# A change to a kernel

A Trainium2 kernel in raw Bass. Each change is traced through the code before it is run; then its result is given, and at the end why.

## The inputs

From the reference program:

~~~python
kernel_name = 'mk_early_fusion_embed_d2_tok_img768_r4_c01d93'
~~~

The reference program's inputs, by name, type and shape:

~~~text
x: float32 [16, 3, 112, 112]
x_txt: int32 [16, 77]
mask_BS_i1_0: int32 [16, 77]
L0_tok_W: float32 [192, 3840]
L0_tok_b: float32 [192]
L0_tok_gamma: float32 [192]
L0_tok_beta: float32 [192]
L0_txt_word_emb: float32 [30522, 192]
L0_txt_pos_emb: float32 [128, 192]
L0_txt_type_emb: float32 [2, 192]
L0_txt_ln_gamma: float32 [192]
L0_txt_ln_beta: float32 [192]
L0_attn_proj: float32 [64, 16]
L0_attn_ln1_g: float32 [192]
L0_attn_ln1_b: float32 [192]
L0_attn_ln2_g: float32 [192]
L0_attn_ln2_b: float32 [192]
L0_attn_W1: float32 [192, 768]
L0_attn_b1: float32 [768]
L0_attn_W2: float32 [768, 192]
L0_attn_b2: float32 [192]
L0_ffn_enc_w: float32 [192, 64]
L0_ffn_enc_b: float32 [64]
L0_ffn_sw_w: float32 [64, 8]
L0_ffn_sw_b: float32 [8]
L0_ffn_w1: float32 [8, 192, 64]
L0_ffn_b1: float32 [8, 64]
L0_ffn_w2: float32 [8, 64, 192]
L0_ffn_b2: float32 [8, 192]
L1_attn_W_q: float32 [192, 192]
L1_attn_W_k: float32 [192, 192]
L1_attn_W_v: float32 [192, 192]
L1_attn_W_o: float32 [192, 192]
L1_ffn_frac: float32 [2, 256]
L1_ffn_Wq: float32 [192, 192]
L1_ffn_bq: float32 [192]
L1_ffn_Wk: float32 [192, 192]
L1_ffn_bk: float32 [192]
L1_ffn_Wv: float32 [192, 192]
L1_ffn_bv: float32 [192]
L1_ffn_Wo: float32 [192, 192]
L1_ffn_bo: float32 [192]
L1_ffn_gamma: float32 []
L1_ffn_ln1_g: float32 [192]
L1_ffn_ln1_b: float32 [192]
L1_ffn_ln2_g: float32 [192]
L1_ffn_ln2_b: float32 [192]
L1_ffn_Wg: float32 [4, 192]
L1_ffn_bg: float32 [4]
L1_ffn_W1: float32 [4, 192, 768]
L1_ffn_b1: float32 [4, 768]
L1_ffn_W2: float32 [4, 768, 192]
L1_ffn_b2: float32 [4, 192]
~~~

## The kernel

This version passes the check below. Parts that the changes do not touch are left out, as marked.

~~~python
from contextlib import ExitStack
import concourse.bass as bass
from concourse import mybir
F32 = mybir.dt.float32
BF16 = mybir.dt.bfloat16
I32 = mybir.dt.int32
ALU = mybir.AluOpType
ACT = mybir.ActivationFunctionType
AX = mybir.AxisListType
B = 16
TI = 49
TW = 64 + 55
TT = 77
T = TI + TT
D = 192
KC = 96
NK = D // KC
HEADS = 12
HD = D // HEADS
HPC = KC // HD
M = 64
F = 768
FC = F // 128
G = 4
GT = G * T
NG = B // G
E0 = 8
R0 = 64
UNITS = 4
C0 = E0 * R0 // 128
E1 = 4
PF = 6
P1B = 4
(V_TOKB, V_TOKG, V_TOKBETA, V_TXTG, V_TXTB, V_L1G, V_L1B, V_L2G, V_L2B, V_FB2,
 V_N1G, V_N1B, V_N2G, V_N2B) = range(14)
def program(nc, p1, tokw, ids, types, word_emb, pos_emb, type_emb, vecs, favor_bd, f_w1, f_b1, f_w2,
            enc_w, sw_w, x_w1, x_b1, x_w2, x_b2, a_w, g_w, gate_w, m_w1, m_b1, m_w2, m_b2, gamma,
            rope, ident_in, causal_in, headmask_in, expand_in, iota_in, out):
    with ExitStack() as ctx:
        def sb(name, shape, dt=F32):
            return ctx.enter_context(nc.sbuf_tensor(name, shape, dt))
        def sem(name):
            return ctx.enter_context(nc.semaphore(name))
        bank = ctx.enter_context(nc.psum_tensor("bank", [128, 8, 512], F32))
        stream = sb("stream", [T, B, D])
        x1 = sb("x1", [T, B, D])
        vec = sb("vec", [T, 14, D])
        ident = sb("ident", [128, 128])
# ... lines 49 to 56 left out
        xs = sb("xs", [T, G, D])
        xt = sb("xt", [KC + 1, 2, NK, T])
        ot = sb("ot", [KC + 1, 2, NK, T])
        xtg = sb("xtg", [KC + 1, NK, GT])
# ... lines 61 to 63 left out
        gabs = sb("gabs", [T, 1])
        gneg = sb("gneg", [T, 1])
        w_bd = sb("w_bd", [KC, HPC * M])
        w_f1 = sb("w_f1", [KC, NK, F])
        w_fb1 = sb("w_fb1", [128, FC])
        w_f2 = sb("w_f2", [128, FC, D])
        w_enc = sb("w_enc", [KC + 1, NK, R0])
# ... lines 71 to 74 left out
        w_xb2 = sb("w_xb2", [E0, D])
        w_a = sb("w_a", [KC, NK, 4 * D])
        w_g = sb("w_g", [KC + 1, NK, 4 * D])
        w_gate = sb("w_gate", [KC + 1, NK, E1])
        w_mb1 = sb("w_mb1", [128, E1, FC])
        w_mb2 = sb("w_mb2", [E1, D])
        w_m1 = sb("w_m1", [KC, E1, NK, F])
        w_m2 = sb("w_m2", [128, E1, FC, D])
        work = sb("work", [128, PF * 5 * D])
        tokw_sb = work[:].rearrange("p (c s d) -> p c s d", c=PF, s=5)
# ... lines 85 to 88 left out
        pos = sb("pos", [TT, D])
        hid = work[:, 0:FC * GT].rearrange("p (f t) -> p f t", f=FC)
        acc = work[0:T, FC * GT:FC * GT + G * D].rearrange("p (t d) -> p t d", t=G)
        st = sb("st", [T, B, 6])
        mean = sb("mean", [T, B])
        rstd = sb("rstd", [T, B])
        var = sb("var", [T, B])
# ... lines 96 to 110 left out
        at = sb("at", [T, 2, D])
# ... lines 112 to 127 left out
        lg = sb("lg", [T, G, E0])
        pe_ = sb("pe_", [T, G, E0])
# ... lines 130 to 134 left out
        oht = sb("oht", [E0, GT])
# ... lines 136 to 139 left out
        def S(name):
            if name not in sems:
                sems[name] = sem(name)
            return sems[name]
        early = [(pos[:], pos_emb), (vec[:], vecs.partition_broadcast(T))]
        weights = [(ident[:], ident_in[0]), (w_bd[:], favor_bd), (w_f1[:], f_w1), (w_fb1[:], f_b1),
                   (w_f2[:], f_w2), (w_enc[:], enc_w), (w_sw[:], sw_w), (w_x1[:], x_w1), (w_xb1[:], x_b1),
                   (w_x2[:], x_w2), (w_xb2[:], x_b2), (iota8[:], iota_in), (w_a[:], a_w), (ropes[:], rope),
                   (headmask[:], headmask_in), (w_g[:], g_w), (gamma_sb[:], gamma.partition_broadcast(T)),
                   (w_gate[:], gate_w), (w_mb1[:], m_b1), (w_mb2[:], m_b2)]
        late = [(w_m1[:], m_w1), (w_m2[:], m_w2)]
        NW = len(weights)
        block = ctx.enter_context(nc.Block())
# ... lines 153 to 159 left out
        def _(sp):
            sp.dma_start(ids_sb[:], ids).then_inc(S("ids_in"), 16)
            sp.dma_start(types_sb[:], types).then_inc(S("ids_in"), 16)
            sp.dma_start(tokw_sb, tokw).then_inc(S("tokw_in"), 16)
            for u in range(P1B):
                sp.dma_start(p1_sb[:, u, :], p1[u]).then_inc(S(f"p1_in{u}"), 16)
                if u == 1:
                    for dst, src in early:
                        sp.dma_start(dst, src).then_inc(S("early_in"), 16)
            for k in range(P1B, B // 2):
                sp.wait_ge(S("tok_mm"), k - P1B + 1)
                sp.dma_start(p1_sb[:, k % P1B, :], p1[k]).then_inc(S(f"p1_in{k % P1B}"), 16)
            sp.wait_ge(S("txt_ready"), 1)
            sp.dma_start(stream[TI:T, :, :], txt[:]).then_inc(S("text_in"), 16)
            for h in range(2):
                place_images(sp, h, 0)
            for g in range(NG):
                sp.wait_ge(S("final"), G * g + G)
                sp.dma_start(out[G * g:G * g + G].rearrange("b t d -> t b d"), stream[:, G * g:G * g + G, :]).then_inc(S("out_done"), 16)
            sp.wait_ge(S("out_done"), 16 * NG)
        def group_loop(eng, front, slot, n):
            front(n, 0)
            with eng.Fori(0, NG - 1) as g:
                slot(g, True)
            slot(NG - 1, False)
        def inside(k):
            return not isinstance(k, int) or 0 <= k < B
        def attention_loop(eng, slot, enter=None, leave=None):
            for b in range(-3, 1):
                slot(b, b % 2)
            with eng.Fori(0, (B - 4) // 2) as i:
                if enter:
                    enter(i)
                for u in range(2):
                    slot(2 * i + (u + 1), (u + 1) % 2)
                if leave:
                    leave()
            for b in range(B - 3, B + 1):
                slot(b, b % 2)
# ... lines 199 to 247 left out
            def kernel_slot(b, u):
                if inside(b - 1):
                    pool.wait_ge(S("f_at"), b)
                    nc.gpsimd.tensor_tensor(x1[:, b - 1, :], x1[:, b - 1, :], at[:, 0, :], ALU.add).then_inc(S("f_x1sum"), 1)
                    pool.wait_ge(S("f_x1sum"), b)
                    nc.gpsimd.tensor_tensor(stream[:, b - 1, :], stream[:, b - 1, :], x1[:, b - 1, :], ALU.add).then_inc(S("f_sum"), 1)
                if inside(b + 2):
                    pool.wait_ge(S("f_xs"), b + 3)
                    nc.gpsimd.tensor_tensor(sq[:, u, :], xs[:, u, :], xs[:, u, :], ALU.mult).then_inc(S("f_sq"), 1)
                if inside(b + 1):
                    pool.wait_ge(S("f_ekexp"), b + 2)
                    nc.gpsimd.tensor_tensor(ek[:, 1 - u, :], ek[:, 1 - u, :], feps[0:T].to_broadcast([T, F]), ALU.add).then_inc(S("f_ek"), 1)
# ... lines 260 to 271 left out
        def _(dve):
            count = {"n": 0, "i": None, "per": 0, "c": 0}
            def enter(i, per):
                count.update(i=i, per=per, c=0)
            def leave(trips):
                assert count["c"] == count["per"], count
                count.update(n=count["n"] + trips * count["per"], i=None, c=0)
            def done(ins):
                ins.then_inc(S("dve_step"), 1)
                if count["i"] is None:
                    count["n"] += 1
                    dve.wait_ge(S("dve_step"), count["n"])
                else:
                    count["c"] += 1
                    dve.wait_ge(S("dve_step"), count["i"] * count["per"] + (count["n"] + count["c"]))
# ... lines 287 to 297 left out
            def count_row(P, src, b):
                nc.vector.bn_stats(st[0:P, b, :], src[0:P, b, :]).then_inc(S("stats"), 1)
# ... lines 300 to 311 left out
            def counted_norms():
                stats[0] += B
                dve.wait_ge(S("rstd_ready"), deviations(T, B, 1e-5))
            def normalise(dst, src, P, b):
                return nc.vector.tensor_scalar(dst, src, mean[0:P, bass.ts(b, 1)], rstd[0:P, bass.ts(b, 1)],
                                               ALU.subtract, ALU.mult)
# ... lines 318 to 331 left out
            def affine(x, P, n, g, b):
                done(nc.vector.tensor_tensor(x, x, vec[0:P, g, :].unsqueeze(1).to_broadcast([P, n, D]), ALU.mult))
                return nc.vector.tensor_tensor(x, x, vec[0:P, b, :].unsqueeze(1).to_broadcast([P, n, D]), ALU.add)
# ... lines 335 to 381 left out
            def per_head(x):
                return x.rearrange("p (k h) -> p k h", k=2).unsqueeze(3).to_broadcast([T, 2, HPC, M])
            feats = bank[0:T, 1:3, 0:HPC * M].rearrange("p k (h m) -> p k h m", m=M)
            def by_heads(x):
                return x.rearrange("p (k h m) -> p k h m", k=2, m=M)
# ... lines 387 to 425 left out
            dve.wait_ge(S("f_sum"), B)
            counted_norms()
            def group_tokens(n, g):
                if n == "x":
                    src, scale = stream, None
                else:
                    src, scale = x1, (V_L2G, V_L2B) if n == "n" else (V_N1G, V_N1B)
                for t in range(G):
                    ins = normalise(xs[:, t, :], src[:, 4 * g + t, :], T, 4 * g + t)
                if scale:
                    done(ins)
                    ins = affine(xs[:], T, G, *scale)
                ins.then_inc(S(n + "_xs"), 1)
            def gelu_slot(g, more):
                if more:
                    enter(g, 2 + 4)
                    dve.wait_ge(S("n_xtmm"), g + 1)
                    group_tokens("n", g + 1)
                for t in range(G):
                    b = 4 * g + t
                    dve.wait_ge(S("n_y"), b + 1)
                    done(nc.vector.tensor_tensor(at[:, t % 2, :], bank[0:T, 4 + t, 0:D], vec[:, V_FB2, :], ALU.add))
                    nc.vector.tensor_tensor(stream[:, b, :], stream[:, b, :], at[:, t % 2, :], ALU.add).then_inc(S("n_sum"), 1)
                    dve.wait_ge(S("n_sum"), b + 1)
                    count_row(T, stream, b)
                if more:
                    leave(NG - 1)
            group_loop(dve, group_tokens, gelu_slot, "n")
            def first_of(dst, values, top):
                n = values.shape[2]
                dve_top = gstat[:, top, :].unsqueeze(2).to_broadcast([T, G, n])
                done(nc.vector.tensor_reduce(gstat[:, top, :], values, AX.X, ALU.max))
                done(nc.vector.tensor_tensor(hit[:, :, 0:n], values, dve_top, ALU.is_ge))
                done(nc.vector.tensor_tensor(hit[:, :, 0:n], hit[:, :, 0:n], iota8[:, 0:n].unsqueeze(1).to_broadcast([T, G, n]), ALU.mult))
                done(nc.vector.tensor_reduce(gstat[:, 3, :], hit[:, :, 0:n], AX.X, ALU.min))
                return nc.vector.tensor_tensor(dst, hit[:, :, 0:n], gstat[:, 3, :].unsqueeze(2).to_broadcast([T, G, n]), ALU.is_equal)
            def softmax(n, logits, name, k):
                done(nc.vector.tensor_reduce(gstat[:, 0, :], logits, AX.X, ALU.max))
                nc.vector.tensor_tensor(lg[:, :, 0:n], logits, gstat[:, 0, :].unsqueeze(2).to_broadcast([T, G, n]),
                                        ALU.subtract).then_inc(S(name + "_lg"), 1)
                dve.wait_ge(S(name + "_exp"), k)
                done(nc.vector.tensor_reduce(gstat[:, 1, :], lg[:, :, 0:n], AX.X, ALU.add))
                done(nc.vector.reciprocal(gstat[:, 1, :], gstat[:, 1, :]))
                done(nc.vector.tensor_tensor(pe_[:, :, 0:n], lg[:, :, 0:n], gstat[:, 1, :].unsqueeze(2).to_broadcast([T, G, n]), ALU.mult))
# ... lines 470 to 530 left out
            def unit_scores(q):
                return bank[0:T, 4 + q, 0:3 * T].rearrange("p (h t) -> p h t", t=T)
            def unit_max(q):
                return nc.vector.tensor_reduce(smax[:, 3 * q:3 * q + 3], unit_scores(q), AX.X, ALU.max)
# ... lines 535 to 629 left out
            attention_loop(dve, standard_slot, lambda i: enter(i, 2 * (2 * 7 + 1)), lambda: leave((B - 4) // 2))
            dve.wait_ge(S("g_sum"), B)
            counted_norms()
            def expert_sums(g, e, start):
                for t in range(G):
                    dve.wait_ge(S("m_y"), 16 * g + (4 * e + t + 1))
                    if e == 2:
                        dve.wait_ge(S("m_bsum"), 4 * g + (t + 1))
                    elif e > 0:
                        dve.wait_ge(S("m_acc"), 16 * g + (4 * e + t - 3))
                    nc.vector.scalar_tensor_tensor(acc[:, t, :], bank[0:T, 4 + t, 0:D], pe_[:, t, E1 + e:E1 + e + 1],
                                                   start[:, t, :], ALU.mult, ALU.add).then_inc(S("m_acc"), 1)
            def mixture_slot(g, more):
                if more:
                    enter(g, 16 + 2 + 1 + 3 + 1 + 2)
                dve.wait_ge(S("m_logits"), g + 1)
                softmax(E1, bank[0:T, 1, 0:G * E1].rearrange("p (t e) -> p t e", e=E1), "m", g + 1)
                p4, o1, o2 = pe_[:, :, 0:E1], onehot[:, :, 0:E1], one2[:, :, 0:E1]
                done(first_of(o1, p4, 2))
                done(nc.vector.scalar_tensor_tensor(lg[:, :, 0:E1], o1, -2.0, p4, ALU.mult, ALU.add))
                done(first_of(o2, lg[:, :, 0:E1], 2))
                done(nc.vector.tensor_tensor(o1, o1, o2, ALU.add))
                nc.vector.tensor_tensor(pe_[:, :, E1:2 * E1], o1, p4, ALU.mult).then_inc(S("m_comb"), 1)
                dve.wait_ge(S("m_comb"), g + 1)
                expert_sums(g, 0, xs)
                dve.wait_ge(S("m_combt"), g + 1)
                nc.vector.tensor_copy(oht[0:E1, :], bank[0:E1, 0, 0:GT]).then_inc(S("m_combts"), 1)
                expert_sums(g, 1, acc)
                for t in range(G):
                    dve.wait_ge(S("m_acc"), 16 * g + (4 + t + 1))
                    nc.vector.tensor_tensor(acc[:, t, :], acc[:, t, :], bank[0:T, 4 + t, 256:256 + D], ALU.add).then_inc(S("m_bsum"), 1)
                if more:
                    group_tokens("m", g + 1)
                expert_sums(g, 2, acc)
                expert_sums(g, 3, acc)
                dve.wait_ge(S("m_acc"), 16 * g + 16)
                for t in range(G):
                    ins = nc.vector.bn_stats(st[:, t, :], acc[:, t, :])
                done(ins)
                moments(T, G, 1e-5, done).then_inc(S("m_var"), 1)
                dve.wait_ge(S("m_rstd"), g + 1)
                for t in range(G):
                    ins = nc.vector.tensor_scalar(acc[:, t, :], acc[:, t, :], mean[:, t:t + 1], rstd[:, t:t + 1], ALU.subtract, ALU.mult)
                done(ins)
                done(affine(acc, T, G, V_N2G, V_N2B))
                for t in range(G):
                    nc.vector.tensor_tensor(stream[:, 4 * g + t, :], stream[:, 4 * g + t, :], acc[:, t, :], ALU.add).then_inc(S("final"), 1)
                dve.wait_ge(S("final"), G * g + G)
                if more:
                    leave(NG - 1)
            group_loop(dve, group_tokens, mixture_slot, "m")
        @block.scalar
        def _(act):
            act.wait_ge(S("early_in"), 16 * len(early))
            for dst, src in weights:
                act.dma_start(dst, src).then_inc(S("weights_in"), 16)
            act.wait_ge(S("words_in1"), 16 * B)
            act.wait_ge(S("tok_mm"), P1B)
            for dst, src in late:
                act.dma_start(dst, src).then_inc(S("late_in"), 16)
            for h in range(2):
                place_images(act, h, 1)
            act.wait_ge(S("weights_in"), 16 * NW)
            act.wait_ge(S("dve_const"), 8)
            act.wait_ge(S("pool_const"), 4)
            def group_tokens(name, g):
                act.wait_ge(S(name + "_xtmm"), g + 1)
                nc.scalar.copy(xtg[0:KC, :, :], bank[0:KC, 0:2, 0:GT]).then_inc(S(name + "_xt"), 1)
            def kernel_slot(b, u):
                if inside(b + 1):
                    act.wait_ge(S("f_eq"), b + 2)
# ... lines 701 to 705 left out
                if inside(b + 2):
# ... lines 707 to 709 left out
                    if inside(b):
                        act.wait_ge(S("f_ctx"), b + 1)
                    nc.scalar.copy(va[:, u, :, 0:HD], xs[:, u, :].rearrange("p (h d) -> p h d", h=HEADS)).then_inc(S("f_va"), 1)
                if inside(b + 1):
                    act.wait_ge(S("f_eksub"), b + 2)
                    nc.scalar.activation(ek[:, 1 - u, :], ek[:, 1 - u, :], ACT.Exp).then_inc(S("f_ekexp"), 1)
            attention_loop(act, kernel_slot)
            def gelu_slot(g, more):
                for f in range(FC):
                    act.wait_ge(S("n_hmm"), FC * g + (f + 1))
                    nc.scalar.activation(hid[:, f, :], bank[:, 2 + f % 2, 0:GT], ACT.Gelu, bias=w_fb1[:, f:f + 1]).then_inc(S("n_hid"), 1)
                if more:
                    group_tokens("n", g + 1)
            group_loop(act, group_tokens, gelu_slot, "n")
            def next_tokens(k):
                act.wait_ge(S("x_xtmm"), k + 1)
                nc.scalar.copy(xtn[0:KC, :, :], bank[0:KC, 0:2, 0:GT]).then_inc(S("x_xt"), 1)
            def encoded(k):
                act.wait_ge(S("x_encmm"), k + 1)
                nc.scalar.copy(enct[0:R0, :], bank[0:R0, 0, 0:GT]).then_inc(S("x_enc"), 1)
            def take_tokens(k):
                act.wait_ge(S("x_lg"), k + 1)
# ... lines 732 to 758 left out
            def attention(n):
                def slot(b, u):
                    if inside(b + 1):
                        act.wait_ge(S(n + "_qkv"), b + 2)
                        if inside(b - 1):
                            act.wait_ge(S(n + "_pv"), b)
                        nc.scalar.copy(vals[:, 1 - u, :], bank[0:T, 0, 256:256 + D]).then_inc(S(n + "_v"), 1)
                    if inside(b) and n == "a":
                        unit_exp(n, b, u, 0)
                    if inside(b - 1):
                        act.wait_ge(S(n + "_otmm"), b)
                        nc.scalar.copy(ot[0:KC, 0, :, :], bank[0:KC, 3, 0:NK * T].rearrange("p (c t) -> p c t", c=NK)).then_inc(S(n + "_ot"), 1)
                    if inside(b + 2):
                        act.wait_ge(S(n + "_xtmm"), b + 3)
                        nc.scalar.copy(xt[0:KC, 0, :, :], bank[0:KC, 0, 0:NK * T].rearrange("p (c t) -> p c t", c=NK)).then_inc(S(n + "_xt"), 1)
                    if inside(b + 1):
                        act.wait_ge(S(n + "_qktmm"), b + 2)
                        nc.scalar.copy(qkt[:], bank[0:KC, 1, 0:2 * NK * T]).then_inc(S(n + "_qkt"), 1)
                    if inside(b):
                        for q in range(n == "a", UNITS):
                            unit_exp(n, b, u, q)
                attention_loop(act, slot)
            attention("a")
            attention("g")
            def mixture_slot(g, more):
                for e in range(E1):
                    if e == 1:
                        act.wait_ge(S("m_lg"), g + 1)
                        nc.scalar.activation(lg[:, :, 0:E1], lg[:, :, 0:E1], ACT.Exp).then_inc(S("m_exp"), 1)
                    for f in range(FC):
                        act.wait_ge(S("m_hmm"), E1 * FC * g + (FC * e + f + 1))
                        nc.scalar.activation(hid[:, f, :], bank[:, 2 + f % 2, 0:GT], ACT.Relu, bias=w_mb1[:, e, f:f + 1]).then_inc(S("m_hid"), 1)
                if more:
                    group_tokens("m", g + 1)
            group_loop(act, group_tokens, mixture_slot, "m")
        @block.tensor
        def _(pe):
            mm = nc.tensor.matmul
# ... lines 797 to 813 left out
            def transpose_group(name, g):
                pe.wait_ge(S(name + "_xs"), g + 1)
                for c in range(NK):
                    for t in range(G):
                        ins = nc.tensor.transpose(bank[0:KC, c, t * T:(t + 1) * T], xs[:, t, c * KC:(c + 1) * KC], ident[0:T, 0:T])
                ins.then_inc(S(name + "_xtmm"), 1)
# ... lines 820 to 864 left out
            attention_loop(pe, kernel_slot)
            def hidden_chunk(n, w, g, f, count):
                if f >= 2:
                    pe.wait_ge(S(n + "_hid"), count - 1)
                for c in range(NK):
                    ins = mm(bank[:, 2 + f % 2, 0:GT], w[:, c, f * 128:(f + 1) * 128], xtg[0:KC, c, :], start=(c == 0), stop=(c == NK - 1))
                ins.then_inc(S(n + "_hmm"), 1)
            def gelu_slot(g, more):
                pe.wait_ge(S("n_xt"), g + 1)
                for f in range(FC):
                    hidden_chunk("n", w_f1, g, f, FC * g + f)
                if more:
                    transpose_group("n", g + 1)
                else:
                    pe.wait_ge(S("n_sum"), G * g)
                pe.wait_ge(S("n_hid"), FC * g + (FC - 1))
                for t in range(G):
                    for f in range(FC):
                        if t == 0 and f == FC - 1:
                            pe.wait_ge(S("n_hid"), FC * g + FC)
                        ins = mm(bank[0:T, 4 + t, 0:D], hid[:, f, t * T:(t + 1) * T], w_f2[:, f, :], start=(f == 0), stop=(f == FC - 1))
                    ins.then_inc(S("n_y"), 1)
            group_loop(pe, transpose_group, gelu_slot, "n")
            def encode(k):
                pe.wait_ge(S("x_xt"), k + 1)
                for c in range(NK):
                    kc = KC + (c == NK - 1)
                    ins = mm(bank[0:R0, 0, 0:GT], w_enc[0:kc, c, :], xtn[0:kc, c, :], start=(c == 0), stop=(c == NK - 1))
                ins.then_inc(S("x_encmm"), 1)
# ... lines 894 to 976 left out
            def attention(n, w):
                def slot(b, u):
                    if inside(b - 1):
                        pe.wait_ge(S(n + "_at"), b)
                        for c in range(NK):
                            ins = nc.tensor.transpose(bank[0:KC, 3, c * T:(c + 1) * T], at[:, 0, c * KC:(c + 1) * KC], ident[0:T, 0:T])
                        ins.then_inc(S(n + "_otmm"), 1)
                    if inside(b + 2):
                        tokens(n, b + 2)
                    if inside(b + 1):
                        queries(n, b + 1)
                    if inside(b - 1):
                        pe.wait_ge(S(n + "_ot"), b)
                        for c in range(NK):
                            kc = KC + (c == NK - 1 and n == "g")
                            ins = mm(bank[0:T, 3, 256:256 + D], ot[0:kc, 0, c, :], w[0:kc, c, 3 * D:4 * D], start=(c == 0), stop=(c == NK - 1))
                        ins.then_inc(S(n + "_o"), 1)
                    if inside(b + 2):
                        projections(n, w, b + 2)
                    if inside(b):
                        transpose_probs(n, b, 0)
                        transpose_probs(n, b, 1)
                        pe.wait_ge(S(n + "_v"), b + 1)
                        unit_values(n, b, u, 0)
                    if n == "a":
                        if inside(b):
                            transpose_probs(n, b, 2)
                            unit_values(n, b, u, 1)
                            transpose_probs(n, b, 3)
                        if inside(b + 1):
                            unit_scores(n, b + 1, 0)
                        if inside(b):
                            unit_values(n, b, u, 2)
                        if inside(b + 1):
                            unit_scores(n, b + 1, 1)
                    else:
                        if inside(b):
                            unit_values(n, b, u, 1)
                        if inside(b + 1):
                            unit_scores(n, b + 1, 0)
                            unit_scores(n, b + 1, 1)
                        if inside(b):
                            transpose_probs(n, b, 2)
                            transpose_probs(n, b, 3)
                            unit_values(n, b, u, 2)
                    if inside(b + 1) and n == "g":
                        unit_scores(n, b + 1, 2)
                    if inside(b):
                        unit_values(n, b, u, 3)
                    if inside(b + 1):
                        if n == "a":
                            unit_scores(n, b + 1, 2)
                        unit_scores(n, b + 1, 3)
                attention_loop(pe, slot)
            attention("a", w_a)
            attention("g", w_g)
            def mixture_slot(g, more):
                pe.wait_ge(S("m_xt"), g + 1)
                for t in range(G):
                    for c in range(NK):
                        kc = KC + (c == NK - 1)
                        ins = mm(bank[0:T, 1, t * E1:(t + 1) * E1], xtg[0:kc, c, t * T:(t + 1) * T], w_gate[0:kc, c, :],
                                 start=(c == 0), stop=(c == NK - 1))
                ins.then_inc(S("m_logits"), 1)
                for e in range(E1):
                    for f in range(FC):
                        if e == 1 and f == FC - 1:
                            pe.wait_ge(S("m_comb"), g + 1)
                            for t in range(G):
                                ins = nc.tensor.transpose(bank[0:E1, 0, t * T:(t + 1) * T], pe_[:, t, E1:2 * E1], ident[0:T, 0:T])
                            ins.then_inc(S("m_combt"), 1)
                        hidden_chunk("m", w_m1[:, e], g, f, E1 * FC * g + (FC * e + f))
                    if more and e == 2:
                        transpose_group("m", g + 1)
                    pe.wait_ge(S("m_hid"), E1 * FC * g + (FC * e + FC - 1))
                    if e == 1:
                        pe.wait_ge(S("m_combts"), g + 1)
                    for t in range(G):
                        if e == 2:
                            pe.wait_ge(S("m_bsum"), 4 * g + (t + 1))
                        elif e > 0:
                            pe.wait_ge(S("m_acc"), 16 * g + (4 * e + t - 3))
                        for f in range(FC):
                            if t == 0 and f == FC - 1:
                                pe.wait_ge(S("m_hid"), E1 * FC * g + (FC * e + FC))
                            ins = mm(bank[0:T, 4 + t, 0:D], hid[:, f, t * T:(t + 1) * T], w_m2[:, e, f, :], start=(f == 0), stop=(f == FC - 1))
                        if e == 1:
                            ins = mm(bank[0:T, 4 + t, 256:256 + D], oht[0:E1, t * T:(t + 1) * T], w_mb2[:], start=True, stop=True)
                        ins.then_inc(S("m_y"), 1)
                pe.wait_ge(S("m_acc"), 16 * g + 16)
            pe.wait_ge(S("late_in"), 16 * len(late))
            group_loop(pe, transpose_group, mixture_slot, "m")
def kernel(**inputs):
    import numpy as np
    import concourse.bacc as bacc
# ... lines 1072 to 1086 left out
    tokw = wt.reshape(5, D, PF, 128).transpose(3, 2, 0, 1)
    def chunks(w, k=KC):
        return w.reshape(w.shape[0] // k, k, w.shape[1]).transpose(1, 0, 2)
    def with_bias(w, b):
        row = np.zeros((1, NK, w.shape[1]), w.dtype)
        row[0, NK - 1] = b
        return np.concatenate([chunks(w), row])
    vecs = np.stack([a[k] for k in (
        "L0_tok_b", "L0_tok_gamma", "L0_tok_beta", "L0_txt_ln_gamma", "L0_txt_ln_beta", "L0_attn_ln1_g",
        "L0_attn_ln1_b", "L0_attn_ln2_g", "L0_attn_ln2_b", "L0_attn_b2", "L1_ffn_ln1_g", "L1_ffn_ln1_b",
        "L1_ffn_ln2_g", "L1_ffn_ln2_b")])
    bd = np.zeros((KC, HPC * M), np.float32)
# ... lines 1099 to 1101 left out
    sign = np.tile([-1.0, 1.0], D // 2)
# ... lines 1103 to 1105 left out
    causal = np.tile(above, (1, 3)).astype(np.float32)
    headmask = np.repeat((np.arange(KC)[:, None] // HD == np.arange(HPC))[:, :, None], T, axis=2).astype(np.float32)
    expand = np.repeat(np.eye(E0, dtype=np.float32), R0, axis=1)
    iota = np.tile(np.arange(E0, dtype=np.float32) - E0, (T, 1))
# ... lines 1110 to 1112 left out
    arrays = {
        "p1": p1, "tokw": tokw, "ids": a["x_txt"].T, "types": a["mask_BS_i1_0"].T,
        "word_emb": a["L0_txt_word_emb"], "pos_emb": a["L0_txt_pos_emb"][:TT], "type_emb": a["L0_txt_type_emb"],
        "vecs": vecs, "favor_bd": bd, "f_w1": chunks(a["L0_attn_W1"]), "f_b1": a["L0_attn_b1"].reshape(FC, 128).T,
        "f_w2": chunks(a["L0_attn_W2"], 128), "enc_w": with_bias(a["L0_ffn_enc_w"], a["L0_ffn_enc_b"]),
        "sw_w": np.concatenate([a["L0_ffn_sw_w"], a["L0_ffn_sw_b"][None]]),
        "x_w1": chunks(a["L0_ffn_w1"].transpose(1, 0, 2).reshape(D, E0 * R0)),
        "x_b1": a["L0_ffn_b1"].reshape(C0, 128).T, "x_w2": chunks(a["L0_ffn_w2"].reshape(E0 * R0, D), 128),
        "x_b2": a["L0_ffn_b2"], "a_w": chunks(qkvo), "g_w": with_bias(qkvo_g, bias_g),
        "gate_w": with_bias(a["L1_ffn_Wg"].T, a["L1_ffn_bg"]),
        "m_w1": a["L1_ffn_W1"].reshape(E1, NK, KC, F).transpose(2, 0, 1, 3),
        "m_b1": a["L1_ffn_b1"].reshape(E1, FC, 128).transpose(2, 0, 1),
        "m_w2": a["L1_ffn_W2"].reshape(E1, FC, 128, D).transpose(2, 0, 1, 3), "m_b2": a["L1_ffn_b2"],
        "gamma": a["L1_ffn_gamma"].reshape(1), "rope": rope, "ident_in": eye, "causal_in": causal,
# ... lines 1127 to 1129 left out
    handles = {k: nc.dram_tensor(k, x.shape, mybir.dt.from_np(x.dtype), kind="ExternalInput").ap()
               for k, x in arrays.items()}
    out = nc.dram_tensor("out", (B, T, D), F32, kind="ExternalOutput").ap()
# ... lines 1133 to 1136 left out
~~~

## The check

Each version is built for the chip and then run in the instruction-level simulator with its race detector on. The run must end, and the outputs must be finite and agree with the reference within bounds. A version can fail by a data race, a semaphore race, a deadlock, NaN or inf, wrong values, a read of memory that it has not written, or a refusal by the build. The simulator fills memory that was never written with NaN and refuses most reads of bytes that still belong to an earlier tile.

## Change 1, to the kernel above

~~~diff
--- before.py
+++ after.py
@@ -21,6 +21,9 @@
 M = 64
 F = 768
 FC = F // 128
+HK = 64
+NH = D // HK
+FP = FC // 2
 G = 4
 GT = G * T
 NG = B // G
@@ -34,7 +37,7 @@
 (V_TOKB, V_TOKG, V_TOKBETA, V_TXTG, V_TXTB, V_L1G, V_L1B, V_L2G, V_L2B, V_FB2,
  V_N1G, V_N1B, V_N2G, V_N2B) = range(14)
 def program(nc, p1, tokw, ids, types, word_emb, pos_emb, type_emb, vecs, favor_bd, f_w1, f_b1, f_w2,
-            enc_w, sw_w, x_w1, x_b1, x_w2, x_b2, a_w, g_w, gate_w, m_w1, m_b1, m_w2, m_b2, gamma,
+            enc_w, sw_w, x_w1, x_b1, x_w2, x_b2, a_w, g_w, gate_w, gate_bias, m_w1, m_b1, m_w2, m_b2, gamma,
             rope, ident_in, causal_in, headmask_in, expand_in, iota_in, out):
     with ExitStack() as ctx:
         def sb(name, shape, dt=F32):
@@ -64,7 +67,7 @@
         gabs = sb("gabs", [T, 1])
         gneg = sb("gneg", [T, 1])
         w_bd = sb("w_bd", [KC, HPC * M])
-        w_f1 = sb("w_f1", [KC, NK, F])
+        w_f1 = sb("w_f1", [128, NH, FP, 128])
         w_fb1 = sb("w_fb1", [128, FC])
         w_f2 = sb("w_f2", [128, FC, D])
         w_enc = sb("w_enc", [KC + 1, NK, R0])
@@ -75,10 +78,11 @@
         w_xb2 = sb("w_xb2", [E0, D])
         w_a = sb("w_a", [KC, NK, 4 * D])
         w_g = sb("w_g", [KC + 1, NK, 4 * D])
-        w_gate = sb("w_gate", [KC + 1, NK, E1])
+        w_gate = sb("w_gate", [128, NH, E1])
+        gate_b = sb("gate_b", [T, E1])
         w_mb1 = sb("w_mb1", [128, E1, FC])
         w_mb2 = sb("w_mb2", [E1, D])
-        w_m1 = sb("w_m1", [KC, E1, NK, F])
+        w_m1 = sb("w_m1", [128, E1, NH, FP, 128])
         w_m2 = sb("w_m2", [128, E1, FC, D])
         work = sb("work", [128, PF * 5 * D])
         tokw_sb = work[:].rearrange("p (c s d) -> p c s d", c=PF, s=5)
@@ -89,6 +93,8 @@
         pos = sb("pos", [TT, D])
         hid = work[:, 0:FC * GT].rearrange("p (f t) -> p f t", f=FC)
         acc = work[0:T, FC * GT:FC * GT + G * D].rearrange("p (t d) -> p t d", t=G)
+        twice = work[0:T, FC * GT + G * D:FC * GT + 3 * G * D].rearrange("p (t c r d) -> p t c r d", t=G, c=NH, r=2)
+        xt3 = sb("xt3", [128, NH, GT])
         st = sb("st", [T, B, 6])
         mean = sb("mean", [T, B])
         rstd = sb("rstd", [T, B])
@@ -146,7 +152,7 @@
                    (w_f2[:], f_w2), (w_enc[:], enc_w), (w_sw[:], sw_w), (w_x1[:], x_w1), (w_xb1[:], x_b1),
                    (w_x2[:], x_w2), (w_xb2[:], x_b2), (iota8[:], iota_in), (w_a[:], a_w), (ropes[:], rope),
                    (headmask[:], headmask_in), (w_g[:], g_w), (gamma_sb[:], gamma.partition_broadcast(T)),
-                   (w_gate[:], gate_w), (w_mb1[:], m_b1), (w_mb2[:], m_b2)]
+                   (w_gate[:], gate_w), (gate_b[:], gate_bias.partition_broadcast(T)), (w_mb1[:], m_b1), (w_mb2[:], m_b2)]
         late = [(w_m1[:], m_w1), (w_m2[:], m_w2)]
         NW = len(weights)
         block = ctx.enter_context(nc.Block())
@@ -426,31 +432,35 @@
             dve.wait_ge(S("f_sum"), B)
             counted_norms()
             def group_tokens(n, g):
-                if n == "x":
-                    src, scale = stream, None
-                else:
-                    src, scale = x1, (V_L2G, V_L2B) if n == "n" else (V_N1G, V_N1B)
-                for t in range(G):
-                    ins = normalise(xs[:, t, :], src[:, 4 * g + t, :], T, 4 * g + t)
-                if scale:
-                    done(ins)
-                    ins = affine(xs[:], T, G, *scale)
+                for t in range(G):
+                    ins = normalise(xs[:, t, :], stream[:, 4 * g + t, :], T, 4 * g + t)
                 ins.then_inc(S(n + "_xs"), 1)
-            def gelu_slot(g, more):
-                if more:
-                    enter(g, 2 + 4)
-                    dve.wait_ge(S("n_xtmm"), g + 1)
-                    group_tokens("n", g + 1)
-                for t in range(G):
-                    b = 4 * g + t
-                    dve.wait_ge(S("n_y"), b + 1)
-                    done(nc.vector.tensor_tensor(at[:, t % 2, :], bank[0:T, 4 + t, 0:D], vec[:, V_FB2, :], ALU.add))
+            def doubled_tokens(n, g, scale, shift):
+                if g > 0:
+                    dve.wait_ge(S(n + "_xs"), 2 * g)
+                for t in range(G):
+                    ins = normalise(xs[:, t, :], x1[:, 4 * g + t, :], T, 4 * g + t)
+                done(ins)
+                done(nc.vector.tensor_tensor(xs[:], xs[:], vec[:, scale, :].unsqueeze(1).to_broadcast([T, G, D]), ALU.mult))
+                if g > 0:
+                    dve.wait_ge(S(n + "_xtmm"), G * g)
+                for r in range(2):
+                    nc.vector.tensor_tensor(twice[:, :, :, r, :], xs[:].rearrange("p t (c d) -> p t c d", d=HK),
+                                            vec[:, shift, :].rearrange("p (c d) -> p c d", d=HK).unsqueeze(1).to_broadcast([T, G, NH, HK]),
+                                            ALU.add).then_inc(S(n + "_xs"), 1)
+            def gelu_slot(g):
+                if g + 1 < NG:
+                    doubled_tokens("n", g + 1, V_L2G, V_L2B)
+                for t in range(G):
+                    b = G * g + t
+                    dve.wait_ge(S("n_y"), G * g + (t | 1) + 1)
+                    done(nc.vector.tensor_tensor(at[:, t % 2, :], bank[0:T, 4 + t // 2, t % 2 * D:(t % 2 + 1) * D], vec[:, V_FB2, :], ALU.add))
                     nc.vector.tensor_tensor(stream[:, b, :], stream[:, b, :], at[:, t % 2, :], ALU.add).then_inc(S("n_sum"), 1)
                     dve.wait_ge(S("n_sum"), b + 1)
                     count_row(T, stream, b)
-                if more:
-                    leave(NG - 1)
-            group_loop(dve, group_tokens, gelu_slot, "n")
+            doubled_tokens("n", 0, V_L2G, V_L2B)
+            for g in range(NG):
+                gelu_slot(g)
             def first_of(dst, values, top):
                 n = values.shape[2]
                 dve_top = gstat[:, top, :].unsqueeze(2).to_broadcast([T, G, n])
@@ -630,20 +640,24 @@
             attention_loop(dve, standard_slot, lambda i: enter(i, 2 * (2 * 7 + 1)), lambda: leave((B - 4) // 2))
             dve.wait_ge(S("g_sum"), B)
             counted_norms()
-            def expert_sums(g, e, start):
-                for t in range(G):
-                    dve.wait_ge(S("m_y"), 16 * g + (4 * e + t + 1))
+            def expert_sums(g, e):
+                for t in range(G):
+                    dve.wait_ge(S("m_y"), 16 * g + (4 * e + (t | 1) + 1))
                     if e == 2:
                         dve.wait_ge(S("m_bsum"), 4 * g + (t + 1))
                     elif e > 0:
                         dve.wait_ge(S("m_acc"), 16 * g + (4 * e + t - 3))
-                    nc.vector.scalar_tensor_tensor(acc[:, t, :], bank[0:T, 4 + t, 0:D], pe_[:, t, E1 + e:E1 + e + 1],
-                                                   start[:, t, :], ALU.mult, ALU.add).then_inc(S("m_acc"), 1)
-            def mixture_slot(g, more):
-                if more:
-                    enter(g, 16 + 2 + 1 + 3 + 1 + 2)
+                    start = twice[:, t, :, 0, :] if e == 0 else acc[:, t, :].rearrange("p (c d) -> p c d", d=HK)
+                    y = bank[0:T, 4 + t // 2, t % 2 * D:(t % 2 + 1) * D]
+                    nc.vector.scalar_tensor_tensor(acc[:, t, :].rearrange("p (c d) -> p c d", d=HK), y.rearrange("p (c d) -> p c d", d=HK),
+                                                   pe_[:, t, E1 + e:E1 + e + 1], start, ALU.mult, ALU.add).then_inc(S("m_acc"), 1)
+            def mixture_slot(g):
                 dve.wait_ge(S("m_logits"), g + 1)
-                softmax(E1, bank[0:T, 1, 0:G * E1].rearrange("p (t e) -> p t e", e=E1), "m", g + 1)
+                raw = lg[:, :, E1:2 * E1]
+                done(nc.vector.tensor_tensor(raw.rearrange("p (r h) e -> p h r e", h=2),
+                                             bank[0:T, 0:2, 0:2 * E1].rearrange("p h (r e) -> p h r e", e=E1),
+                                             gate_b[:].unsqueeze(1).unsqueeze(1).to_broadcast([T, 2, 2, E1]), ALU.add))
+                softmax(E1, raw, "m", g + 1)
                 p4, o1, o2 = pe_[:, :, 0:E1], onehot[:, :, 0:E1], one2[:, :, 0:E1]
                 done(first_of(o1, p4, 2))
                 done(nc.vector.scalar_tensor_tensor(lg[:, :, 0:E1], o1, -2.0, p4, ALU.mult, ALU.add))
@@ -651,17 +665,18 @@
                 done(nc.vector.tensor_tensor(o1, o1, o2, ALU.add))
                 nc.vector.tensor_tensor(pe_[:, :, E1:2 * E1], o1, p4, ALU.mult).then_inc(S("m_comb"), 1)
                 dve.wait_ge(S("m_comb"), g + 1)
-                expert_sums(g, 0, xs)
+                expert_sums(g, 0)
                 dve.wait_ge(S("m_combt"), g + 1)
                 nc.vector.tensor_copy(oht[0:E1, :], bank[0:E1, 0, 0:GT]).then_inc(S("m_combts"), 1)
-                expert_sums(g, 1, acc)
-                for t in range(G):
+                expert_sums(g, 1)
+                for t in range(G):
+                    dve.wait_ge(S("m_b"), g + 1)
                     dve.wait_ge(S("m_acc"), 16 * g + (4 + t + 1))
-                    nc.vector.tensor_tensor(acc[:, t, :], acc[:, t, :], bank[0:T, 4 + t, 256:256 + D], ALU.add).then_inc(S("m_bsum"), 1)
-                if more:
-                    group_tokens("m", g + 1)
-                expert_sums(g, 2, acc)
-                expert_sums(g, 3, acc)
+                    nc.vector.tensor_tensor(acc[:, t, :], acc[:, t, :], bank[0:T, t // 2, t % 2 * D:(t % 2 + 1) * D], ALU.add).then_inc(S("m_bsum"), 1)
+                if g + 1 < NG:
+                    doubled_tokens("m", g + 1, V_N1G, V_N1B)
+                expert_sums(g, 2)
+                expert_sums(g, 3)
                 dve.wait_ge(S("m_acc"), 16 * g + 16)
                 for t in range(G):
                     ins = nc.vector.bn_stats(st[:, t, :], acc[:, t, :])
@@ -675,9 +690,9 @@
                 for t in range(G):
                     nc.vector.tensor_tensor(stream[:, 4 * g + t, :], stream[:, 4 * g + t, :], acc[:, t, :], ALU.add).then_inc(S("final"), 1)
                 dve.wait_ge(S("final"), G * g + G)
-                if more:
-                    leave(NG - 1)
-            group_loop(dve, group_tokens, mixture_slot, "m")
+            doubled_tokens("m", 0, V_N1G, V_N1B)
+            for g in range(NG):
+                mixture_slot(g)
         @block.scalar
         def _(act):
             act.wait_ge(S("early_in"), 16 * len(early))
@@ -692,9 +707,10 @@
             act.wait_ge(S("weights_in"), 16 * NW)
             act.wait_ge(S("dve_const"), 8)
             act.wait_ge(S("pool_const"), 4)
-            def group_tokens(name, g):
-                act.wait_ge(S(name + "_xtmm"), g + 1)
-                nc.scalar.copy(xtg[0:KC, :, :], bank[0:KC, 0:2, 0:GT]).then_inc(S(name + "_xt"), 1)
+            def doubled_tokens(n, g):
+                for t in range(G):
+                    act.wait_ge(S(n + "_xtmm"), G * g + t + 1)
+                    nc.scalar.copy(xt3[:, :, t * T:(t + 1) * T], bank[:, t % 2, 0:NH * T].rearrange("p (c t) -> p c t", c=NH)).then_inc(S(n + "_xt"), 1)
             def kernel_slot(b, u):
                 if inside(b + 1):
                     act.wait_ge(S("f_eq"), b + 2)
@@ -714,13 +730,15 @@
                     act.wait_ge(S("f_eksub"), b + 2)
                     nc.scalar.activation(ek[:, 1 - u, :], ek[:, 1 - u, :], ACT.Exp).then_inc(S("f_ekexp"), 1)
             attention_loop(act, kernel_slot)
-            def gelu_slot(g, more):
+            def gelu_slot(g):
                 for f in range(FC):
-                    act.wait_ge(S("n_hmm"), FC * g + (f + 1))
-                    nc.scalar.activation(hid[:, f, :], bank[:, 2 + f % 2, 0:GT], ACT.Gelu, bias=w_fb1[:, f:f + 1]).then_inc(S("n_hid"), 1)
-                if more:
-                    group_tokens("n", g + 1)
-            group_loop(act, group_tokens, gelu_slot, "n")
+                    act.wait_ge(S("n_hmm"), FP * g + f // 2 + 1)
+                    nc.scalar.activation(hid[:, f, :], bank[:, 2 + 4 * ((FP * g + f // 2) % 2) + f % 2, 0:GT], ACT.Gelu, bias=w_fb1[:, f:f + 1]).then_inc(S("n_hid"), 1)
+                if g + 1 < NG:
+                    doubled_tokens("n", g + 1)
+            doubled_tokens("n", 0)
+            for g in range(NG):
+                gelu_slot(g)
             def next_tokens(k):
                 act.wait_ge(S("x_xtmm"), k + 1)
                 nc.scalar.copy(xtn[0:KC, :, :], bank[0:KC, 0:2, 0:GT]).then_inc(S("x_xt"), 1)
@@ -780,17 +798,20 @@
                 attention_loop(act, slot)
             attention("a")
             attention("g")
-            def mixture_slot(g, more):
+            def mixture_slot(g):
                 for e in range(E1):
                     if e == 1:
                         act.wait_ge(S("m_lg"), g + 1)
                         nc.scalar.activation(lg[:, :, 0:E1], lg[:, :, 0:E1], ACT.Exp).then_inc(S("m_exp"), 1)
                     for f in range(FC):
-                        act.wait_ge(S("m_hmm"), E1 * FC * g + (FC * e + f + 1))
-                        nc.scalar.activation(hid[:, f, :], bank[:, 2 + f % 2, 0:GT], ACT.Relu, bias=w_mb1[:, e, f:f + 1]).then_inc(S("m_hid"), 1)
-                if more:
-                    group_tokens("m", g + 1)
-            group_loop(act, group_tokens, mixture_slot, "m")
+                        pair = FP * (E1 * g + e) + f // 2
+                        act.wait_ge(S("m_hmm"), pair + 1)
+                        nc.scalar.activation(hid[:, f, :], bank[:, 2 + 4 * (pair % 2) + f % 2, 0:GT], ACT.Relu, bias=w_mb1[:, e, f:f + 1]).then_inc(S("m_hid"), 1)
+                if g + 1 < NG:
+                    doubled_tokens("m", g + 1)
+            doubled_tokens("m", 0)
+            for g in range(NG):
+                mixture_slot(g)
         @block.tensor
         def _(pe):
             mm = nc.tensor.matmul
@@ -869,22 +890,43 @@
                 for c in range(NK):
                     ins = mm(bank[:, 2 + f % 2, 0:GT], w[:, c, f * 128:(f + 1) * 128], xtg[0:KC, c, :], start=(c == 0), stop=(c == NK - 1))
                 ins.then_inc(S(n + "_hmm"), 1)
-            def gelu_slot(g, more):
-                pe.wait_ge(S("n_xt"), g + 1)
+            def doubled_tokens(n, g, ts):
+                pe.wait_ge(S(n + "_xs"), 2 * g + 2)
+                for t in ts:
+                    if t >= 2:
+                        pe.wait_ge(S(n + "_xt"), G * g + t - 1)
+                    for c in range(NH):
+                        ins = nc.tensor.transpose(bank[:, t % 2, c * T:(c + 1) * T], twice[:, t, c, :, :].rearrange("p r d -> p (r d)"), ident[0:T, 0:T])
+                    ins.then_inc(S(n + "_xtmm"), 1)
+            def hidden_pair(n, w, p, pair):
+                if pair >= 2:
+                    pe.wait_ge(S(n + "_hid"), 2 * (pair - 1))
+                for c in range(NH):
+                    for h in range(2):
+                        rows = slice(HK * h, HK * h + HK)
+                        ins = mm(bank[:, 2 + 4 * (pair % 2) + h, 0:GT], w[rows, c, p, :], xt3[rows, c, :], start=(c == 0), stop=(c == NH - 1))
+                ins.then_inc(S(n + "_hmm"), 1)
+            def outputs(n, w, t, chunks):
                 for f in range(FC):
-                    hidden_chunk("n", w_f1, g, f, FC * g + f)
-                if more:
-                    transpose_group("n", g + 1)
-                else:
-                    pe.wait_ge(S("n_sum"), G * g)
-                pe.wait_ge(S("n_hid"), FC * g + (FC - 1))
-                for t in range(G):
-                    for f in range(FC):
-                        if t == 0 and f == FC - 1:
-                            pe.wait_ge(S("n_hid"), FC * g + FC)
-                        ins = mm(bank[0:T, 4 + t, 0:D], hid[:, f, t * T:(t + 1) * T], w_f2[:, f, :], start=(f == 0), stop=(f == FC - 1))
-                    ins.then_inc(S("n_y"), 1)
-            group_loop(pe, transpose_group, gelu_slot, "n")
+                    if t == 0:
+                        pe.wait_ge(S(n + "_hid"), chunks + f + 1)
+                    ins = mm(bank[0:T, 4 + t // 2, t % 2 * D:(t % 2 + 1) * D], hid[:, f, t * T:(t + 1) * T], w[:, f, :], start=(f == 0), stop=(f == FC - 1))
+                ins.then_inc(S(n + "_y"), 1)
+            def gelu_slot(g):
+                pe.wait_ge(S("n_xt"), G * g + G)
+                for p in range(FP):
+                    hidden_pair("n", w_f1, p, FP * g + p)
+                if g + 1 < NG:
+                    doubled_tokens("n", g + 1, (0, 1))
+                for t in range(G):
+                    if t % 2 == 0 and g > 0:
+                        pe.wait_ge(S("n_sum"), G * (g - 1) + t + 2)
+                    outputs("n", w_f2, t, FC * g)
+                    if t == 1 and g + 1 < NG:
+                        doubled_tokens("n", g + 1, (2, 3))
+            doubled_tokens("n", 0, range(G))
+            for g in range(NG):
+                gelu_slot(g)
             def encode(k):
                 pe.wait_ge(S("x_xt"), k + 1)
                 for c in range(NK):
@@ -1030,42 +1072,42 @@
                 attention_loop(pe, slot)
             attention("a", w_a)
             attention("g", w_g)
-            def mixture_slot(g, more):
-                pe.wait_ge(S("m_xt"), g + 1)
-                for t in range(G):
-                    for c in range(NK):
-                        kc = KC + (c == NK - 1)
-                        ins = mm(bank[0:T, 1, t * E1:(t + 1) * E1], xtg[0:kc, c, t * T:(t + 1) * T], w_gate[0:kc, c, :],
-                                 start=(c == 0), stop=(c == NK - 1))
+            def mixture_slot(g):
+                pe.wait_ge(S("m_xt"), G * g + G)
+                for r in range(G // 2):
+                    for c in range(NH):
+                        for h in range(2):
+                            rows = slice(HK * h, HK * h + HK)
+                            t = 2 * r + h
+                            ins = mm(bank[0:T, h, r * E1:(r + 1) * E1], xt3[rows, c, t * T:(t + 1) * T], w_gate[rows, c, :],
+                                     start=(c == 0), stop=(c == NH - 1))
                 ins.then_inc(S("m_logits"), 1)
                 for e in range(E1):
-                    for f in range(FC):
-                        if e == 1 and f == FC - 1:
+                    for p in range(FP):
+                        if e == 1 and p == FP - 1:
                             pe.wait_ge(S("m_comb"), g + 1)
                             for t in range(G):
                                 ins = nc.tensor.transpose(bank[0:E1, 0, t * T:(t + 1) * T], pe_[:, t, E1:2 * E1], ident[0:T, 0:T])
                             ins.then_inc(S("m_combt"), 1)
-                        hidden_chunk("m", w_m1[:, e], g, f, E1 * FC * g + (FC * e + f))
-                    if more and e == 2:
-                        transpose_group("m", g + 1)
-                    pe.wait_ge(S("m_hid"), E1 * FC * g + (FC * e + FC - 1))
+                        hidden_pair("m", w_m1[:, e], p, FP * (E1 * g + e) + p)
+                    if e == E1 - 1 and g + 1 < NG:
+                        pe.wait_ge(S("m_bsum"), G * g + G)
+                        doubled_tokens("m", g + 1, (0, 1))
+                    for t in range(G):
+                        if t % 2 == 0 and E1 * g + e > 0:
+                            pe.wait_ge(S("m_acc"), G * (E1 * g + e - 1) + t + 2)
+                        outputs("m", w_m2[:, e], t, FC * (E1 * g + e))
+                        if t == 1 and e == E1 - 1 and g + 1 < NG:
+                            doubled_tokens("m", g + 1, (2, 3))
                     if e == 1:
                         pe.wait_ge(S("m_combts"), g + 1)
-                    for t in range(G):
-                        if e == 2:
-                            pe.wait_ge(S("m_bsum"), 4 * g + (t + 1))
-                        elif e > 0:
-                            pe.wait_ge(S("m_acc"), 16 * g + (4 * e + t - 3))
-                        for f in range(FC):
-                            if t == 0 and f == FC - 1:
-                                pe.wait_ge(S("m_hid"), E1 * FC * g + (FC * e + FC))
-                            ins = mm(bank[0:T, 4 + t, 0:D], hid[:, f, t * T:(t + 1) * T], w_m2[:, e, f, :], start=(f == 0), stop=(f == FC - 1))
-                        if e == 1:
-                            ins = mm(bank[0:T, 4 + t, 256:256 + D], oht[0:E1, t * T:(t + 1) * T], w_mb2[:], start=True, stop=True)
-                        ins.then_inc(S("m_y"), 1)
-                pe.wait_ge(S("m_acc"), 16 * g + 16)
+                        for t in range(G):
+                            ins = mm(bank[0:T, t // 2, t % 2 * D:(t % 2 + 1) * D], oht[0:E1, t * T:(t + 1) * T], w_mb2[:], start=True, stop=True)
+                        ins.then_inc(S("m_b"), 1)
             pe.wait_ge(S("late_in"), 16 * len(late))
-            group_loop(pe, transpose_group, mixture_slot, "m")
+            doubled_tokens("m", 0, range(G))
+            for g in range(NG):
+                mixture_slot(g)
 def kernel(**inputs):
     import numpy as np
     import concourse.bacc as bacc
@@ -1087,6 +1129,9 @@
     tokw = wt.reshape(5, D, PF, 128).transpose(3, 2, 0, 1)
     def chunks(w, k=KC):
         return w.reshape(w.shape[0] // k, k, w.shape[1]).transpose(1, 0, 2)
+    def paired(w):
+        n = w.shape[1] // 256
+        return w.reshape(NH, HK, n, 2, 128).transpose(3, 1, 0, 2, 4).reshape(128, NH, n, 128)
     def with_bias(w, b):
         row = np.zeros((1, NK, w.shape[1]), w.dtype)
         row[0, NK - 1] = b
@@ -1113,14 +1158,14 @@
     arrays = {
         "p1": p1, "tokw": tokw, "ids": a["x_txt"].T, "types": a["mask_BS_i1_0"].T,
         "word_emb": a["L0_txt_word_emb"], "pos_emb": a["L0_txt_pos_emb"][:TT], "type_emb": a["L0_txt_type_emb"],
-        "vecs": vecs, "favor_bd": bd, "f_w1": chunks(a["L0_attn_W1"]), "f_b1": a["L0_attn_b1"].reshape(FC, 128).T,
+        "vecs": vecs, "favor_bd": bd, "f_w1": paired(a["L0_attn_W1"]), "f_b1": a["L0_attn_b1"].reshape(FC, 128).T,
         "f_w2": chunks(a["L0_attn_W2"], 128), "enc_w": with_bias(a["L0_ffn_enc_w"], a["L0_ffn_enc_b"]),
         "sw_w": np.concatenate([a["L0_ffn_sw_w"], a["L0_ffn_sw_b"][None]]),
         "x_w1": chunks(a["L0_ffn_w1"].transpose(1, 0, 2).reshape(D, E0 * R0)),
         "x_b1": a["L0_ffn_b1"].reshape(C0, 128).T, "x_w2": chunks(a["L0_ffn_w2"].reshape(E0 * R0, D), 128),
         "x_b2": a["L0_ffn_b2"], "a_w": chunks(qkvo), "g_w": with_bias(qkvo_g, bias_g),
-        "gate_w": with_bias(a["L1_ffn_Wg"].T, a["L1_ffn_bg"]),
-        "m_w1": a["L1_ffn_W1"].reshape(E1, NK, KC, F).transpose(2, 0, 1, 3),
+        "gate_w": np.tile(a["L1_ffn_Wg"].T.reshape(NH, HK, E1).transpose(1, 0, 2), (2, 1, 1)), "gate_bias": a["L1_ffn_bg"],
+        "m_w1": np.stack([paired(w) for w in a["L1_ffn_W1"]], axis=1),
         "m_b1": a["L1_ffn_b1"].reshape(E1, FC, 128).transpose(2, 0, 1),
         "m_w2": a["L1_ffn_W2"].reshape(E1, FC, 128, D).transpose(2, 0, 1, 3), "m_b2": a["L1_ffn_b2"],
         "gamma": a["L1_ffn_gamma"].reshape(1), "rope": rope, "ident_in": eye, "causal_in": causal,
~~~

### Trace

1. Inventory, in diff order.
 - Constants: HK=64, NH=3, FP=3. New argument `gate_bias`.
 - SBUF: `w_f1` [128,3,3,128], `w_gate` [128,3,4], `gate_b` [T,4], `w_m1` [128,4,3,3,128], `twice` (view of `work`), `xt3` [128,3,504]. `gate_b` joins `weights`.
 - DVE: `group_tokens` reduced to the stream case, `doubled_tokens` added; `gelu_slot`, `expert_sums`, `mixture_slot` unrolled; semaphores n_xs, m_xs, n_xtmm, m_xtmm, n_y, m_y, m_b (new).
 - ACT: copies into `xt3`, hidden chunks read from banks 2, 3, 6, 7.
 - PE: transposes of `twice` to banks 0 and 1, `hidden_pair`, `outputs` to banks 4 and 5, gate into banks 0 and 1, second bias into banks 0 and 1.
 - Host: `paired`, tiled gate weight.

2. Space. `w_f1` falls from 6144 to 4608 bytes per partition, `w_m1` from 24576 to 18432; `xt3` adds 6048, the gate pieces 32. The net is 1600 bytes less. `twice` covers columns 3024+768=3792 to 5328 of 5760; `hid` ends at 3024 and `acc` at 3792, so no overlap. Its size 4·3·2·64=1536 agrees. The views on left-out lines may share `work`; `twice` is live only in the n and m phases, entered after `f_sum` and `g_sum` reach B.

3. Weight layout. `paired` splits rows as (c,d) and columns as (p,h,j), and gives row h·64+d, then c, p, j. `hidden_pair` takes `w[rows, c, p, :]`, so bank 2+4·(pair%2)+h holds chunk f=2p+h. ACT reads `2 + 4*(...%2) + f % 2` with f//2=p. Same chunk. The transpose of `twice[:, t, c, :, :]` is [T,128]→[128,T], with both halves the same 64 features, so either row half of `xt3` matches. Stacking on axis 1 gives [128,4,3,3,128], as the tile.

4. Are two open groups in one bank possible? In `hidden_pair` the h=0 and h=1 chains alternate but sit in banks 2 and 3 (or 6 and 7). The gate chains alternate between banks 0 and 1; r=0 finishes before r=1 starts. In `outputs`, t=0 closes before t=1 starts at column 192, ending at 384. The Trainium skill's PSUM page says a first matmul clears bits and not data, so the completed neighbour survives. Different row tiles (rows 0 and 64) never write one bank concurrently: h selects both.

5. Does one increment on the h=1 matmul cover the h=0 chain? The TensorE page states that matmuls start and end in program order even over row tiles. The increment sits on the last issued one.

6. Hidden bank reuse. Pair 2 waits hid≥2, chunks 0 and 1, the readers of banks 2 and 3. Pair 3 waits 4. In m with g=1, e=0, p=0, pair=12 waits 22, the end of pair 10. Last, pair 47 waits 92, the end of pair 45. All match 2·(pair−1).

7. DVE `doubled_tokens`. g=0: four normalises, `done`, multiply, `done`, two adds to n_xs=2. g=1: waits n_xs≥2 (old reads of `xs` over), then n_xtmm≥4 (the group 0 transposes have read `twice`), then n_xs=4. g=3: waits 6 and 12. PE waits `2 * g + 2`: 2, 4, 8 at the last. In m, DVE also reads `twice` in `expert_sums(g, 0)`; `m_acc` ≥16g+4+t+1 is awaited before the next overwrite.

8. Transposes and copies. For group 1, t=0 and 1 go to banks 0 and 1 after PE has waited n_xt≥4. t=2 waits n_xt≥5 (copy of t=0 out of bank 0), t=3 waits 6. ACT waits 5, 6, 7, 8. Does the copy overwrite `xt3` under the hidden matmuls? The transposes are issued after all pairs of the group, and the copy waits for them. In m they come at `e == E1 - 1`, after its pairs. Closed.

9. Deadlock in n? PE slot 0: pairs, then transposes 0 and 1 of group 1 (needs n_xs 4, which DVE gives without y), then outputs 0 and 1 (needs n_hid 1..6), then t=2 needs n_xt 5. ACT makes it after its six gelus, having n_xtmm 5. DVE slot 1 wants n_xtmm≥8, which PE gives in slot 0 without n_sum. PE slot 1 t=0 waits n_sum≥2, from DVE slot 0 with n_y≥2. No cycle. Slot 3 waits n_sum 10 and 12.

10. Bank 4 and 5 conflicts. DVE waits `(t | 1) + 1`: 2, 2, 4, 4, so both halves are written first. PE refills bank 4 after sums 0 and 1, bank 5 after 2 and 3. In m: e=1, g=0 waits m_acc 2 and 4; g=3, e=3 waits 4·14+2=58 and 60. The sums of expert index 14 are 57..60, so right.

11. Gate. Chain t=2r+h is in bank h at r·4. DVE reads `bank[0:T, 0:2, 0:2*E1]` as (h,r,e) and writes `raw` as (h,r) over G=(r h), also 2r+h. `raw` is columns 4..7 of `lg`, eight wide; softmax then writes columns 0..3 after the `done`. Bias is now an add of `gate_b`, so the ones row is not needed. One PSUM input, one SBUF input, legal on VectorE. `gate_b` is in `weights`; ACT waits 16·NW before its copies, on which m_logits depends.

12. Banks 0 and 1 in m. Gate writes after m_xt≥4g+4. Combination transposes overwrite bank 0 after m_comb, past the logits read. DVE copies `oht`, and PE waits m_combts before the bias matmuls to `bank[0:T, t // 2, ...]`. DVE waits `m_b` g+1, then reads; PE waits m_bsum≥4g+4 before the next transposes. Each handover is covered.

13. Deadlock in m? PE e=1 pair 5 waits m_comb. DVE needs m_exp, which ACT issues after the e=0 chunks, already computed. The e=1 outputs wait m_acc 2 and 4, from expert 0, whose y is issued. DVE at e=1 sums needs y of e=1; m_combts was incremented before that. Then m_b frees the bias sums. DVE `doubled_tokens(g+1)` waits m_xtmm≥4(g+1), given one group back. At e=3 PE wants m_bsum and m_xs, both before the e=2 sums. No cycle. The removed `m_acc ≥ 16*g+16` wait is replaced by step 10's waits.

14. Phase entries. Banks 6 and 7 in m had score reads by DVE, before m_xs; ACT's earlier reads precede its m_xt. After n, ACT's reads of 6 and 7 are covered by PE's n_hid wait, and DVE's reads of 4 and 5 precede its x tokens. Details of `unit_scores` and the routed slots are left out.

15. Step counter. With `enter` gone, `count["i"]` is None, so each `done` adds one and waits on that number. `leave` had reset it after attention. Consistent. `hid` overwrite: ACT's next chunk waits on pairs issued after the previous outputs.

16. Weighing: no fault was found. The riskiest new access is the transposes of t=2 and 3 into banks 0 and 1 in the midst of outputs, closed by `pe.wait_ge(S(n + "_xt"), G * g + t - 1)`. A pass is forecast, with residual risk in left-out lines.

Verdict before the run: it passes the check (chance of passing: 86 in 100).

### Result

The version passed the check. It also gave the right result on a Trainium2 chip.

## Why change 1 passed

A near version failed with a data race:

~~~text
RaceCondition: Single-core race (core 0)
WRITE(xs) without proper synchronization with prior op READ(xs) which is DVE instruction #448, but this WRITE is only synchronized with DVE instructions through #446.
Prior Instruction I-1002 : DVE TensorTensor out=[dt.float32@work_set+3856:[[5760, 126], [128, 12], [1, 64]]] in=[dt.float32@xs_set:[[768, 126], [1, 768]], dt.float32@vec_set+1536:[[2688, 126], [0, 4], [1, 192]]] op=AluOpType.add  update:S[n_xs]++1
[cut]
~~~

From that version to this one:

~~~diff
--- before.py
+++ after.py
@@ -437,4 +437,6 @@
                 ins.then_inc(S(n + "_xs"), 1)
             def doubled_tokens(n, g, scale, shift):
+                if g > 0:
+                    dve.wait_ge(S(n + "_xs"), 2 * g)
                 for t in range(G):
                     ins = normalise(xs[:, t, :], x1[:, 4 * g + t, :], T, 4 * g + t)
~~~

The most fragile handover is between two DVE calls of `doubled_tokens`. The last instructions of a call are the two adds that read `xs` and write `twice`. They increment `n_xs`, and no `done` follows them. In `gelu_slot(0)` the next DVE work is the call for group 1, whose first `normalise` overwrites `xs`. The `dve_step` wait of the preceding multiply does not reach those adds.

The line that closes this is `dve.wait_ge(S(n + "_xs"), 2 * g)`. At g=1 it demands 2, which both adds must supply. The later `n_xtmm` wait protects `twice` and comes only after `xs` has been rewritten.

The near version lacks exactly this wait. Its message names the prior read as #448, with output offset 3856 = 3792 + 64, the r=1 add. The write is synchronized only through #446, likely the multiply. The writer is not printed, and is likely a group 1 `normalise`.

The message decides the case: one DVE instruction following another does not order a write after an earlier read in the checker, so a wait is needed. The Trainium skill measures stale reads for a same-engine read-after-write. For this write-after-read it states no hazard.

In the earlier kernel `dve.wait_ge(S("n_xtmm"), g + 1)` stood before the n phase rewrote `xs`; PE raised it only after waiting for `n_xs`.

The trace in hindsight. The forecast was right. Step 7 decided it: it places `n_xs` ≥ 2 before the group 1 normalises and says that the old reads of `xs` are then over, the very pair in the near version's message. Step 16 nevertheless ranked the transposes of t=2 and 3 as the riskiest access and did not return to the `xs` wait. Steps 2 and 14 rested partly on left-out lines, for the other views of `work` and for the phase entries. The passing run settles those for the simulator, and the right result on the chip agrees.

To carry over. When a DVE helper ends with reads of a buffer and only increments a semaphore, and unrolling or a moved wait puts its next call directly behind it, check that a wait that covers those reads (on that semaphore, or on one that another engine raised only after waiting for it) or an explicit drain stands before the first overwrite of the buffer, not merely before the overwrite of the helper's output.
